# A change to a kernel

A Trainium2 kernel in raw Bass. Each change is traced through the code before it is run; then its result is given, and at the end why.

## The inputs

From the reference program:

~~~python
kernel_name = 'mk_gnn_ffn_d1_gnn_r8_256db6'
~~~

The reference program's inputs, by name, type and shape:

~~~text
x: float32 [2500, 256]
src: int32 [80000]
dst: int32 [80000]
L0_gnn_W: float32 [4, 256, 64]
L0_gnn_a_src: float32 [4, 64]
L0_gnn_a_dst: float32 [4, 64]
L0_ffn_gamma: float32 [256]
L0_ffn_beta: float32 [256]
L0_ffn_Wr: float32 [256, 8]
L0_ffn_br: float32 [8]
L0_ffn_W1: float32 [8, 256, 512]
L0_ffn_b1: float32 [8, 512]
L0_ffn_W2: float32 [8, 512, 256]
L0_ffn_b2: float32 [8, 256]
~~~

## The kernel

This version passes the check below. Parts that the changes do not touch are left out, as marked.

~~~python
import concourse.bass as bass
from concourse import mybir
from contextlib import ExitStack
class Chain:
    def __init__(self, eng, sem):
        self.eng, self.sem, self.done, self.trip, self.per_trip, self.base = eng, sem, 0, 0, 0, 0
    def link(self, ins):
        self.done += 1
        ins.then_inc(self.sem, 1)
        self.eng.wait_ge(self.sem, self.done + self.trip * self.per_trip)
    def enter(self, trip, per_trip):
        self.trip, self.per_trip, self.base = trip, per_trip, self.done
    def leave(self, trips):
        assert self.done - self.base == self.per_trip, (self.done - self.base, self.per_trip)
        self.done = self.base + trips * self.per_trip
        self.trip, self.per_trip = 0, 0
def gat_moe_kernel(nc, x, src, dst, gnn_w, a_src, a_dst, gamma, beta, wr, br, w1, b1, w2, b2, out):
    fp32, bf16, i32 = mybir.dt.float32, mybir.dt.bfloat16, mybir.dt.int32
    ALU = mybir.AluOpType
    ACT = mybir.ActivationFunctionType
    AX = mybir.AxisListType
    P = 128
    N, F = x.shape
    H, _, FO = gnn_w.shape
    HF = H * FO
    KF = F // P
    E = src.shape[0]
    TPR = 5
    RL = TPR * P
    Q = E // RL
    assert Q * RL == E and Q <= P
    NB = (N + P - 1) // P
    LASTB = N - (NB - 1) * P
    CHUNKS = E // P
    G = (CHUNKS + 2 * NB - 1) // 2
    NT = 2 * G
    PH = 32
    NPH = (NT + PH - 1) // PH
    TG = (NPH * PH + P - 1) // P
    TABT = TG * P
    RING = 128
    AHEAD = 80
    SUB = P // PH
    KINDS = 3
    BT = 8
    GB = BT // 2
    NBAT = NT // BT
    PB = PH // BT
    assert NT % BT == 0 and CHUNKS * P == E and RING % PH == 0 and H * PH == P
    MW = HF + H
    NE, _, HID = w1.shape
    FC = HID // P
    BS = 256
    BM = BS // P
    TOP = 2
    NBLK = (TOP * N + NE * (BS - 1)) // BS
    EG = (N + BS - 1) // BS
    BIG = 1e38
    EPS = 1e-5
    h_tab = nc.dram_tensor("h_tab", (NB * P, MW), fp32).ap()
    ed_tab = nc.dram_tensor("ed_tab", (TABT * P + NB * P, H), fp32).ap()
    ed_parts = ed_tab[0:TABT * P, :].rearrange("(t i r) h -> i t (r h)", i=SUB, r=PH)
    ds_tab = nc.dram_tensor("ds_tab", (CHUNKS, 2 * P), i32).ap()
    rs_tab = nc.dram_tensor("rs_tab", (TABT, P), fp32).ap()
    chain_tab = nc.dram_tensor("chain_tab", (2, 1 + TABT * SUB), fp32).ap()
    z_tab = nc.dram_tensor("z_tab", (NB * P, F), fp32).ap()
    ys_tab = nc.dram_tensor("ys_tab", (TOP * NB * P + NBLK * BS, F), fp32).ap()
    NH = NBLK * BM
    dst_rows = dst.rearrange("(q j) -> q j", q=Q)
# ... lines 70 to 72 left out
    with ctx:
        def sb(name, shape, dt=fp32):
            return ctx.enter_context(nc.sbuf_tensor(name, shape, dt))
        def sem(name):
            return ctx.enter_context(nc.semaphore(name))
        psum = ctx.enter_context(nc.psum_tensor("psum", [P, 8, 512], fp32))
        bank = [psum[:, i, :] for i in range(8)]
        ring = sb("ring", [P, RING, MW])
        ring_flat = ring[:, :, :].rearrange("p s w -> p (s w)")
        used = [0]
        def early(width, dt=fp32):
            a = ring_flat[:, used[0]:used[0] + width]
            used[0] += width
            return a if dt == fp32 else a.bitcast(dt)
        xs0 = early(NB * F).rearrange("p (b f) -> p b f", b=NB)
        xT0 = early(4 * F).rearrange("p (u b k n) -> p u b k n", u=2, b=2, k=KF)
        h_stage = early(4 * MW).rearrange("p (u b f) -> p u b f", u=2, b=2)
        wide = HF + 2 * H
        w_ext = early(KF * wide).rearrange("p (k w) -> p k w", k=KF)
        a_bc = early(2 * HF).rearrange("p (s f) -> p s f", s=2)
        w_tmp = early(2 * HF).rearrange("p (s f) -> p s f", s=2)
        q_tmp = early(NB * Q).rearrange("p (b q) -> p b q", b=NB)
        diag = early(Q)
        ends_i = early(1, i32)
        ends_f = early(1)
        drow = early(NB * RL, i32).rearrange("p (u j) -> p u j", u=NB)
        brow = early(RL, i32)
        lay = early(TG * 2 * P, i32).rearrange("p (g e) -> p g e", g=TG)
        lay_d, lay_s = lay[:, :, 0:P], lay[:, :, P:2 * P]
        D_f, s_f = (early(TG * P).rearrange("p (g e) -> p g e", g=TG) for _ in range(2))
        RS_rows = early(TG * P).rearrange("p (g e) -> p g e", g=TG)
        flags = early(2 * TG * SUB).rearrange("p (n g i) -> p n g i", n=2, g=TG)
        first_key, last_key = early(TG + 1), early(TG)
        bigs = early(NPH * PH)
        cols = early(2 * TG).rearrange("p (n g) -> p n g", n=2)
        row_src = early(P)
        shift = early(P)
        corner = early(P)
        st0 = early(NB * 6).rearrange("p (b s) -> p b s", s=6)
        mean, rstd, sm1, sm2, qn, node_id, node_half = (early(NB) for _ in range(7))
        qi = early(NB, i32)
        start = early(NB + 1)
        qb, qbm, cnt, S_col, p128 = (early(1) for _ in range(5))
        qbi = early(1, i32)
        diagS = early(NB + 1)
        S_r, lo_c, hi_c, nt, T2, off = (early(NB + 1) for _ in range(6))
        S_i, lo_i, hi_i, nt_i = (early(NB + 1, i32) for _ in range(4))
        d_off, full = early(NB), early(NB)
        tile_id, blk_of, chunk, pad, d_sub, key = (early(TG) for _ in range(6))
        chunk_i = early(TG, i32)
# ... lines 123 to 129 left out
        X, seeds = sb("X", [P, 2, P]), sb("seeds", [P, 2, P])
        runs = sb("runs", [P, KINDS, P])
        TB = sb("TB", [P, 2, P])
# ... lines 133 to 135 left out
        OHB = 4
# ... lines 137 to 141 left out
        ident = sb("ident", [P, P])
        ones = sb("ones", [P, P])
        iota_f = sb("iota_f", [P, P])
# ... lines 145 to 147 left out
        KH = KINDS * H
        at_links = [0]
        def link_row(width, rows_=PH):
            a = links[0:rows_, at_links[0]:at_links[0] + width]
            at_links[0] += width
            return a
# ... lines 154 to 168 left out
        NCOL = NE * FC + 2 * KF
# ... lines 170 to 201 left out
        FREED = (RING - PH) * MW
# ... lines 203 to 210 left out
        PAIRS = TOP * NB
# ... lines 212 to 216 left out
        CH = 10
# ... lines 218 to 222 left out
        def over_x(width):
            a = x_again_flat[:, parts[0]:parts[0] + width]
            parts[0] += width
            assert parts[0] <= NB * F
            return a
        w1_now = over_x(2 * KF * HID).rearrange("p (u k h) -> p u k h", u=2, k=KF)
        XB = 4
# ... lines 230 to 234 left out
        OUT_SET = 4
        yA = xn1
        yB = w1_all.rearrange("p e w -> p (e w)")[:, 0:NB * F].rearrange("p (b f) -> p b f", b=NB)
        lane_oh = shared[:, 0:PAIRS * P // 2].bitcast(bf16).rearrange("p (i n) -> p i n", i=PAIRS)
        col_oh = exA_flat[:, 0:PAIRS * NH].bitcast(bf16).rearrange("p (i s c) -> p i s c", i=PAIRS, s=2)
        assert used[0] <= RING * MW, used
        s_const, s_pool, s_dve = sem("s_const"), sem("s_pool"), sem("s_dve")
        x_in, w_in, a_in, ends_in = (sem(n) for n in ("x_in", "w_in", "a_in", "ends_in"))
        pads_set, bigs_set, ed_filled = sem("pads_set"), sem("bigs_set"), sem("ed_filled")
        row_diag, row_ends, q_ready = sem("row_diag"), sem("row_ends"), sem("q_ready")
        qb_ready, half_ready, counted, ds_put = (sem(n) for n in ("qb_ready", "half_ready", "counted", "ds_put"))
        brow_in, S_diag, S_done = sem("brow_in"), sem("S_diag"), sem("S_done")
        chunks_ready, lay_in = sem("chunks_ready"), sem("lay_in")
        lay_ready, lay_T, lay_copied = sem("lay_ready"), sem("lay_T"), sem("lay_copied")
        cols_T, row_made, rows_in = sem("cols_T"), sem("row_made"), sem("rows_in")
        rs_stored, rs_in = sem("rs_stored"), sem("rs_in")
        rows_got = [sem(f"rows_got{u}") for u in range(NB)]
        var_ready, std_ready = sem("var_ready"), sem("std_ready")
        X_SETS = ((0, NB),)
        wext_ready = sem("wext_ready")
        xn_ready, xT_done, xT_copied, h_done, h_copied = (
            sem(n) for n in ("xn_ready", "xT_done", "xT_copied", "h_done", "h_copied"))
        h_stored = [sem(f"h_stored{u}") for u in range(2)]
# ... lines 258 to 275 left out
        NSUM = len(sums)
# ... lines 277 to 279 left out
        SETS = ((0, 4), (4, 12), (12, NB))
# ... lines 281 to 298 left out
        block = ctx.enter_context(nc.Block())
        def numbers(engine, table, first, count, lo, hi):
            return nc.values_load_multi_w_load_instructions(
                table[0:1, first:first + count], engines=[engine], min_val=lo, max_val=hi,
                skip_runtime_bounds_check_because="counts of a path that is bounded by its construction")[1]
        NCONST = 9
        LAYOUT_AT = (6, 7, 8)
        @block.sync
        def _(sp):
            with nc.allow_non_contiguous_dma(reason="one element a row"):
                sp.dma_start(ends_i[0:Q, :], dst_rows[:, RL - 1:RL]).then_inc(ends_in, 16)
            ds_rows = ds_tab.rearrange("c (n p) -> c n p", n=2)
            for n, chunks in enumerate((dst_chunks, src_chunks)):
                sp.dma_start(ds_rows[:, n, :], chunks).then_inc(ds_put, 16)
            sp.wait_ge(pads_set, 1)
            full = (NB - 1) * P
            sp.dma_start(xs0[:, 0:NB - 1, :], x[0:full, :].rearrange("(b p) f -> p b f", p=P))\
              .then_inc(x_in, 16)
            sp.dma_start(xs0[0:LASTB, NB - 1, :], x[full:N, :]).then_inc(x_in, 16)
            for k in range(KF):
                sp.dma_start(w_ext[:, k, 0:HF].rearrange("p (h o) -> p h o", h=H),
                             gnn_w[:, k * P:(k + 1) * P, :].rearrange("h f o -> f h o"))\
                  .then_inc(w_in, 16)
            for s, a in enumerate((a_src, a_dst)):
                sp.dma_start(a_bc[:, s, :], a.rearrange("h o -> (h o)").partition_broadcast(P))\
                  .then_inc(a_in, 16)
            sp.wait_ge(bigs_set, 1)
            fill = ed_tab[0:NPH * PH * P, :].rearrange("(p a) h -> p (a h)", p=P)
# ... lines 327 to 346 left out
            def load_chain(f):
                if f >= 2:
                    sp.wait_ge(gates_made, f - 1)
                first = f * PH * SUB
                sp.dma_start(goes[f % 2][:, 0:P], chain_tab[0, first:first + P].partition_broadcast(PH))\
                  .then_inc(chain_in[f % 2], 16)
                sp.dma_start(goes[f % 2][:, P:2 * P + 1], chain_tab[1, first:first + P + 1].partition_broadcast(PH))\
                  .then_inc(chain_in[f % 2], 16)
            def load_X(f):
                if f >= 2:
                    sp.wait_ge(seeds_laid, f - 1)
                for i in range(SUB):
                    sp.dma_start(X[i * PH:(i + 1) * PH, f % 2, :], ed_parts[i, f * PH:(f + 1) * PH, :])\
                      .then_inc(X_in[f % 2], 16)
# ... lines 361 to 376 left out
            def rows_of(table, first, lo, hi):
                return table[first + lo * P:first + hi * P, :].rearrange("(b p) f -> p b f", p=P)
            def load_w2(e):
                sp.dma_start(w2_all[:, e, :, :], w2[e, :, :].rearrange("(c p) f -> p c f", p=P))\
                  .then_inc(w2_in, 16)
# ... lines 382 to 416 left out
        def _(pool):
            for m in (ident, shift, corner):
                pool.memset(m[:, :], 0.0).then_inc(s_pool, 1)
            pool.memset(ones[:, :], 1.0).then_inc(s_const, 1)
            pool.wait_ge(s_pool, 3)
            for m, base, mult, width in ((ident, 0, 1, P), (shift, -1, 1, P), (corner, P - 1, P, P)):
                pool.affine_select(out=m[:, :], in_=m[:, :], compare_op=ALU.not_equal, fill=1.0,
                                   base=base, pattern=[[-1, width]], channel_multiplier=mult)\
                    .then_inc(s_const, 1)
            for t, pattern, mult in ((iota_f, [[1, P]], 0), (pcol, [[1, 1]], 1), (p128, [[1, 1]], P),
                                     (node_id, [[P, NB]], 1), (tile_id, [[P, TG]], 1)):
                pool.iota(t[:, :], pattern=pattern, base=0, channel_multiplier=mult,
                          allow_small_or_imprecise_dtypes=True).then_inc(s_const, 1)
            pool.wait_ge(qb_ready, 1)
            pool.indirect_dma_start(
                out=brow, out_offset=None, in_=dst_rows,
                in_offset=bass.IndirectOffsetOnAxis(ap=qbi[:, 0:1], axis=0)).then_inc(brow_in, 16)
            pool.wait_ge(q_ready, 1)
            for b in range(NB):
                pool.indirect_dma_start(
                    out=drow[:, b, :], out_offset=None, in_=dst_rows,
                    in_offset=bass.IndirectOffsetOnAxis(ap=qi[:, b:b + 1], axis=0)).then_inc(rows_got[b], 16)
            pool.wait_ge(chunks_ready, 1)
            pool.wait_ge(ds_put, 32)
            for g in range(TG):
                pool.indirect_dma_start(
                    out=lay[:, g, :], out_offset=None, in_=ds_tab,
                    in_offset=bass.IndirectOffsetOnAxis(ap=chunk_i[:, g:g + 1], axis=0)).then_inc(lay_in, 16)
            pool.wait_ge(spos_ready, 1)
            pool.wait_ge(ed_filled, 16 * H)
            for b in range(NB):
                if b % 2 == 0:
                    pool.wait_ge(e_copied, b // 2 + 1)
                pool.indirect_dma_start(
                    out=ed_tab, out_offset=bass.IndirectOffsetOnAxis(ap=spos[:, b:b + 1], axis=0),
                    in_=e_node[:, b, H:2 * H], in_offset=None).then_inc(ed_put, 16)
            pool.wait_ge(h_stored[0], 16 * ((NB // 2 + 1) // 2))
            pool.wait_ge(h_stored[1], 16 * (NB // 2 // 2))
# ... lines 455 to 466 left out
            def fetch_slots(j):
                u = j % XB
                if j >= XB:
                    pool.wait_ge(xsT_done, j - XB + 1)
                for m in range(BM):
                    pool.indirect_dma_start(
                        out=xs_in[:, u, m, :], out_offset=None, in_=z_tab,
                        in_offset=bass.IndirectOffsetOnAxis(ap=node_ix[:, BM * j + m:BM * j + m + 1], axis=0))\
                        .then_inc(xs_got[u], 16)
            def put_slots(j):
                u = j % 2
                pool.wait_ge(y_ready, j + 1)
                for m in range(BM):
                    pool.indirect_dma_start(
                        out=ys_tab,
                        out_offset=bass.IndirectOffsetOnAxis(ap=dest_ix[:, BM * j + m:BM * j + m + 1], axis=0),
                        in_=y_out[:, u, m, :], in_offset=None).then_inc(y_put[u], 16)
            pool.wait_ge(where_ready, 1)
            pool.wait_ge(z_stored, 16 * len(SETS))
# ... lines 486 to 488 left out
                if j and j + XB - 1 < NBLK:
                    fetch_slots(j + XB - 1)
                put_slots(j)
        @block.tensor
        def _(pe):
            pe.wait_ge(s_const, NCONST)
            pe.wait_ge(row_diag, 1)
            pe.matmul(bank[7][:, 0:Q], ones[0:Q, :], diag[0:Q, :], start=True, stop=True)\
              .then_inc(row_ends, 1)
            pe.wait_ge(S_diag, 1)
            pe.matmul(bank[7][:, Q:Q + NB + 1], ones[0:NB + 1, :], diagS[0:NB + 1, :], start=True, stop=True)\
              .then_inc(S_done, 1)
            def transposes(i):
                pe.wait_ge(xn_ready, 2 * i + 2)
                if i >= 2:
                    pe.wait_ge(xT_copied, i - 1)
                for b in range(2):
                    for k in range(KF):
                        last = pe.transpose(bank[i % 2][:, (b * KF + k) * P:(b * KF + k + 1) * P],
                                            xs0[:, 2 * i + b, k * P:(k + 1) * P], ident[:, :])
                last.then_inc(xT_done, 1)
            def project(i):
                pe.wait_ge(xT_copied, i + 1)
                if i >= 2:
                    pe.wait_ge(h_copied, i - 1)
                for b in range(2):
                    for k in range(KF):
                        last = pe.matmul(bank[2 + 2 * (i % 2) + b][:, 0:wide], xT0[:, i % 2, b, k, :],
                                         w_ext[:, k, :], start=(k == 0), stop=(k == KF - 1))
                last.then_inc(h_done, 1)
            def layout_T(n):
                if n == 0:
                    pe.wait_ge(lay_ready, 1)
                else:
                    pe.wait_ge(lay_copied, (1, 3)[n - 1])
                for m in range(4):
                    g = 4 * n + m
                    rows_of_tiles = D_f[:, g, :] if g < TG else s_f[:, g - TG, :]
                    last = pe.transpose(soft[:, m * P:(m + 1) * P], rows_of_tiles, ident[:, :])
                last.then_inc(lay_T, 1)
# ... lines 529 to 545 left out
            def factor(f):
                pe.wait_ge(oh_row_ready, f)
                if f > 1:
                    pe.wait_ge(fac_used, f - 1)
                return pe.matmul(soft[:, 0:H], oh_row[:, :], fm1[:, :], start=True, stop=True)
            def batch(n):
                pe.wait_ge(weighed, n + 1)
                pe.wait_ge(oh_made, n + 1)
                for g in range(GB):
                    G_at = n * GB + g
                    if G_at >= NSUM:
                        pe.wait_ge(flushed, G_at - NSUM + 1)
                    for r in range(2):
                        t = n * BT + 2 * g + r
                        pe.matmul(sums[G_at % NSUM][:, 0:MW], dst_oh[:, n % OHB, 2 * g + r, :],
                                  ring[:, t % RING, :], start=(r == 0), stop=(r == 1))
                pe.drain().then_inc(batch_done, 1)
# ... lines 563 to 583 left out
            def nodes_T(i):
                pe.wait_ge(x1_made, 1 + sum(2 * i + 2 > hi for _, hi in SETS))
                if i >= 2:
                    pe.wait_ge(xT1_copied, i - 1)
                for b in range(2):
                    for k in range(KF):
                        last = pe.transpose(bank[i % 2][:, (k * 2 + b) * P:(k * 2 + b + 1) * P],
                                            acc[:, 2 * i + b, k * P:(k + 1) * P], ident[:, :])
                last.then_inc(xT1_done, 1)
            def router(i):
                pe.wait_ge(xT1_copied, i + 1)
                for b in range(2):
                    at = (2 * i + b) * NE
                    for k in range(KF):
                        last = pe.matmul(bank[2][:, at:at + NE], xT1[:, i % 2, k, b, :], wr_g[:, k, :],
                                         start=(k == 0), stop=(k == KF - 1))
                last.then_inc(logits_done, 1)
# ... lines 601 to 621 left out
            def slots_T(j):
                u = j % 2
                pe.wait_ge(xs_got[j % XB], 16 * BM * (j // XB + 1))
                if j >= 2:
                    pe.wait_ge(xsT_copied, KF * (j - 1))
                for k in range(KF):
                    for m in range(BM):
                        last = pe.transpose(bank[u][:, k * BS + m * P:k * BS + (m + 1) * P],
                                            xs_in[:, j % XB, m, k * P:(k + 1) * P], ident[:, :])
                last.then_inc(xsT_done, 1)
# ... lines 632 to 664 left out
                if j + 2 < NBLK:
                    slots_T(j + 2)
                layer_2(j)
        @block.scalar
        def _(act):
            def count(b):
                act.wait_ge(rows_got[b], 16)
                act.activation(drow[:, b, :], drow[:, b, :], ACT.Sign, scale=-1.0, bias=node_half[:, b:b + 1],
                               accum_out=start[:, b:b + 1]).then_inc(counted, 1)
            def x_root(n):
                lo, hi = X_SETS[n]
                act.wait_ge(var_ready, n + 1)
                act.activation(rstd[:, lo:hi], sm1[:, lo:hi], ACT.Sqrt).then_inc(std_ready, 1)
            def turned(i):
                act.wait_ge(xT_done, i + 1)
                if i >= 2:
                    act.wait_ge(h_done, i - 1)
                act.activation(xT0[:, i % 2, :, :, :].rearrange("p b k n -> p (b k n)"), bank[i % 2],
                               ACT.Copy).then_inc(xT_copied, 1)
            act.wait_ge(half_ready, 1)
            for b in range(NB):
                count(b)
            x_root(0)
            def layout_copies(n):
                act.wait_ge(lay_T, n + 1)
                width = NPH * PH
                if n == 0:
                    act.activation(Dcol[:, 0:4 * P], soft, ACT.Copy).then_inc(lay_copied, 1)
                elif n == 1:
                    act.activation(Dcol[:, 4 * P:width], soft[:, 0:width - 4 * P], ACT.Copy)\
                       .then_inc(lay_copied, 1)
                    act.activation(srcP[:, 0:2 * P], soft[:, 2 * P:4 * P], ACT.Copy).then_inc(lay_copied, 1)
                else:
                    act.activation(srcP[:, 2 * P:width], soft[:, 0:width - 2 * P], ACT.Copy)\
                       .then_inc(lay_copied, 1)
            turned(0)
            for i in range(NB // 2):
# ... lines 702 to 707 left out
                if i >= 2:
                    act.wait_ge(h_stored[i % 2], 16 * (i // 2))
                act.activation(h_stage[:, i % 2, :, :], two[:, :, 0:MW], ACT.Copy).then_inc(h_copied, 1)
                if i in LAYOUT_AT:
                    layout_copies(LAYOUT_AT.index(i))
# ... lines 713 to 716 left out
            def one_hots(n):
                if n >= OHB:
                    act.wait_ge(batch_done, n - OHB + 1)
                for k in range(BT):
                    t = n * BT + k
                    last = act.activation(dst_oh[:, n % OHB, k, :], iota_f[:, :], ACT.Square, scale=-1.0,
                                          bias=Dcol[:, t:t + 1])
                last.then_inc(squared, 1)
                act.wait_ge(squared, n + 1)
                batch = dst_oh[:, n % OHB, :, :].rearrange("p t d -> p (t d)")
                act.activation(batch, batch, ACT.Relu, scale=-1.0, bias=ones[:, 0:1]).then_inc(oh_made, 1)
            def lay_seeds(f):
                act.wait_ge(X_in[f % 2], 16 * SUB * (f // 2 + 1))
                if f >= 2:
                    act.wait_ge(z_ready, f - 1)
                act.activation(seeds[:, f % 2, :].rearrange("p (h r) -> p h r", h=H),
                               X[:, f % 2, :].rearrange("p (r h) -> p h r", h=H), ACT.Copy).then_inc(seeds_laid, 1)
            def exponents(f):
                act.wait_ge(z_ready, f + 1)
                if f:
                    act.wait_ge(turned_w, f)
                act.activation(Ex[:, :], Z[:, :], ACT.Exp).then_inc(ex_ready, 1)
                if f:
                    act.wait_ge(gap_made, f)
                    act.activation(fm[:, :], old[:, :], ACT.Exp).then_inc(fac_made, 1)
            act.wait_ge(rs_in, 16 * SUB)
            act.activation(RS_all[:, :, 0:P].rearrange("p f (h r) -> p f h r", h=H),
                           rs_part.unsqueeze(2).broadcast_to([P, NPH, H, PH]), ACT.Copy).then_inc(rs_laid, 1)
            act.wait_ge(lay_copied, 4)
            act.wait_ge(rows_read, 1)
# ... lines 747 to 765 left out
            def root(n):
                lo, hi = SETS[n]
                act.wait_ge(var_ready, n + 1 + len(X_SETS))
                act.activation(rstd1[:, lo:hi], tmp1[:, lo:hi], ACT.Sqrt).then_inc(std_ready, 1)
            def normalise(n):
                act.wait_ge(norm_ready, n + 1)
                for b in range(*SETS[n]):
                    act.activation(xn1[:, b, :], acc[:, b, 0:HF], ACT.Identity, scale=rstd1[:, b:b + 1],
                                   bias=shift1[:, b:b + 1]).then_inc(normed, 1)
            def nodes_T(lo, hi):
                for i in range(lo, hi):
                    act.wait_ge(xT1_done, i + 1)
                    if i >= 2:
                        act.wait_ge(logits_done, i - 1)
                    act.activation(xT1[:, i % 2, :, :, :].rearrange("p k b n -> p (k b n)"), bank[i % 2],
                                   ACT.Copy).then_inc(xT1_copied, 1)
            nodes_T(0, 5)
            root(0)
# ... lines 784 to 795 left out
            for n in range(1, PAIRS // CH, 2):
# ... lines 797 to 801 left out
                of = lane_oh[:, n * CH:(n + 1) * CH, :].rearrange("p i n -> p (i n)")
                act.activation(of, of, ACT.Relu, scale=-1.0, bias=ones[:, 0:1]).then_inc(lanes_made, 1)
            act.activation(fm[:, :], fm[:, :], ACT.Gelu)
            def hidden(j, u, first=False):
                e = act.value_load(blk_e[0:1, bass.ds(j, 1)], min_val=0, max_val=NE - 1)
                if not first:
                    act.wait_ge(l2_done, j - 1)
                for c in range(FC):
                    if c % 2 == 0:
                        act.wait_ge(l1_done, FC // 2 * j + c // 2 + 1)
                    act.activation(hT[:, u, c, :],
                                   bank[2 + 2 * u + c // 2][:, c % 2 * BS:(c % 2 + 1) * BS], ACT.Gelu,
                                   bias=b1_T[:, bass.ds(e * FC + c, 1)]).then_inc(gelu_done, 1)
            act.wait_ge(pos_ready, 1)
            act.wait_ge(b1_T_ready, 1)
# ... lines 817 to 834 left out
        def _(v):
            c = Chain(v, s_dve)
            v.memset(xs0[:, NB - 1, :], 0.0).then_inc(pads_set, 1)
            v.memset(bigs, -BIG).then_inc(bigs_set, 1)
            for t in (part_ends, C):
                v.memset(t[:, :], 0.0)
            v.memset(A_row[:, 0:1], -BIG)
            v.memset(D_row[:, P:P + 1], -BIG)
            v.memset(RS_all[:, :, P:P + 1], -BIG)
            v.wait_ge(ends_in, 16)
            c.link(v.tensor_copy(ends_f[0:Q, :], ends_i[0:Q, :]))
            v.wait_ge(s_const, NCONST)
            v.tensor_scalar(diag[0:Q, :], ident[0:Q, 0:Q], ends_f[0:Q, 0:1], None, ALU.mult)\
             .then_inc(row_diag, 1)
            v.wait_ge(row_ends, 1)
            c.link(v.tensor_scalar(q_tmp[:, 0, :], bank[7][:, 0:Q], p128[:, 0:1], None,
                                   ALU.is_lt, ALU.add, accum_out=qb[:, 0:1]))
            c.link(v.tensor_scalar(qbm[:, :], qb[:, :], float(Q - 1), None, ALU.min))
            v.tensor_copy(qbi[:, :], qbm[:, :]).then_inc(qb_ready, 1)
            c.link(v.tensor_tensor(q_tmp, bank[7][:, 0:Q].unsqueeze(1).broadcast_to([P, NB, Q]),
                                   node_id[:, :].unsqueeze(2).broadcast_to([P, NB, Q]), ALU.is_lt))
            c.link(v.tensor_reduce(qn[:, :], q_tmp, AX.X, ALU.add))
            c.link(v.tensor_scalar(qn[:, :], qn[:, :], float(Q - 1), None, ALU.min))
            v.tensor_copy(qi[:, :], qn[:, :]).then_inc(q_ready, 1)
            v.tensor_scalar(node_half, node_id, -0.5, None, ALU.add).then_inc(half_ready, 1)
            v.wait_ge(brow_in, 16)
            c.link(v.tensor_scalar(brow, brow, p128[:, 0:1], None, ALU.is_lt, ALU.add, accum_out=cnt[:, 0:1]))
            c.link(v.scalar_tensor_tensor(S_col[:, :], qbm[:, :], float(RL), cnt[:, :], ALU.mult, ALU.add))
            v.tensor_scalar(diagS[0:NB + 1, :], ident[0:NB + 1, 0:NB + 1], S_col[0:NB + 1, 0:1], None, ALU.mult)\
             .then_inc(S_diag, 1)
            v.wait_ge(S_done, 1)
            c.link(v.tensor_copy(S_r, bank[7][:, Q:Q + NB + 1]))
            c.link(v.tensor_copy(S_i, S_r))
            c.link(v.tensor_scalar(lo_i, S_i, 7, None, ALU.arith_shift_right))
# ... lines 869 to 893 left out
            c.link(v.scalar_tensor_tensor(key, blk_of, 4096.0, d_sub, ALU.mult, ALU.add))
            v.wait_ge(x_in, 32)
            def x_stats(lo, hi):
                of = slice(lo, hi)
                for b in range(lo, hi):
                    last = v.bn_stats(st0[:, b, :], xs0[:, b, :])
                c.link(last)
                c.link(v.tensor_tensor(mean[:, of], st0[:, of, 1], st0[:, of, 4], ALU.add))
                c.link(v.tensor_scalar(mean[:, of], mean[:, of], 0.5, None, ALU.mult))
                c.link(v.tensor_tensor(sm1[:, of], st0[:, of, 1], st0[:, of, 4], ALU.subtract))
                c.link(v.tensor_tensor(sm1[:, of], sm1[:, of], sm1[:, of], ALU.mult))
                c.link(v.tensor_tensor(sm2[:, of], st0[:, of, 2], st0[:, of, 5], ALU.add))
                c.link(v.scalar_tensor_tensor(sm1[:, of], sm1[:, of], F / 4.0, sm2[:, of], ALU.mult, ALU.add))
                v.tensor_scalar(sm1[:, of], sm1[:, of], 1.0 / F, EPS, ALU.mult, ALU.add).then_inc(var_ready, 1)
            def x_normal(lo, hi):
                for b in range(lo, hi):
                    v.tensor_scalar(xs0[:, b, :], xs0[:, b, :], mean[:, b:b + 1], rstd[:, b:b + 1],
                                    ALU.subtract, ALU.mult).then_inc(xn_ready, 1)
            x_stats(0, NB)
            v.wait_ge(w_in, 16 * KF)
            v.wait_ge(a_in, 32)
            for k in range(KF):
                for s in range(2):
                    c.link(v.tensor_tensor(w_tmp[:, s, :], w_ext[:, k, 0:HF], a_bc[:, s, :], ALU.mult))
                c.link(v.tensor_reduce(
                    w_ext[:, k, HF:wide], w_tmp.rearrange("p s (h o) -> p (s h) o", h=H), AX.X, ALU.add))
            v.nop().then_inc(wext_ready, 1)
            v.wait_ge(counted, NB)
            c.link(v.memset(start[:, NB:NB + 1], float(E)))
            c.link(v.tensor_scalar(start[:, 0:NB], start[:, 0:NB], 0.5, 0.5 * RL, ALU.mult, ALU.add))
            c.link(v.scalar_tensor_tensor(start[:, 0:NB], qn[:, :], float(RL), start[:, 0:NB],
                                          ALU.mult, ALU.add))
            v.nop().then_inc(start_ready, 1)
            v.wait_ge(std_ready, 1)
            c.link(v.reciprocal(rstd[:, :], rstd[:, :]))
            x_normal(0, 4)
            v.wait_ge(next_done, 1)
# ... lines 931 to 935 left out
            c.link(v.tensor_tensor(sm1[:, :], sm1[:, :], sm2[:, :], ALU.mult))
            v.tensor_tensor(spos[:, :], sm1[:, :], start[:, 0:NB], ALU.add).then_inc(spos_ready, 1)
            x_normal(4, NB)
            v.wait_ge(lay_in, 16 * TG)
# ... lines 940 to 962 left out
            c.link(v.tensor_tensor(flags[:, 1, :, SUB - 1], bank[7][:, 400:400 + TG], last_key, ALU.is_equal))
            v.tensor_scalar(flags, flags, 1.0, BIG, ALU.subtract, ALU.mult).then_inc(flags_made, 1)
            v.wait_ge(flags_made, 1)
            v.wait_ge(spos_ready, 1)
# ... lines 967 to 972 left out
            def flush(n):
                blks = numbers(mybir.EngineType.DVE, blk_i, n * GB, GB, 0, NB - 1)
                v.wait_ge(batch_done, n + 1)
                for g in range(GB):
                    a = acc[:, bass.ds(blks[g], 1), :].rearrange("p b w -> p (b w)")
                    v.tensor_tensor(a, a, sums[(n * GB + g) % NSUM][:, 0:MW], ALU.add).then_inc(flushed, 1)
                    v.wait_ge(flushed, n * GB + g + 1)
            def gates(f):
                w, before, behind = goes[f % 2][:, 0:P], goes[f % 2][:, P:2 * P], goes[f % 2][:, P + 1:2 * P + 1]
                v.wait_ge(chain_in[f % 2], 32 * (f // 2 + 1))
                v.tensor_tensor(gF, w, before, ALU.add)
                v.tensor_tensor(gB, w, behind, ALU.add)
                v.tensor_scalar(cF, before, mF[:, 0:1], None, ALU.mult)
                v.tensor_scalar(cB, behind, mB[:, 0:1], None, ALU.mult).then_inc(gates_made, 1)
                v.wait_ge(seeds_laid, f + 1)
                c.link(v.tensor_tensor_scan(runs[:, 2, :], RS_all[:, f, 0:P], seeds[:, f % 2, :], -BIG,
                                            ALU.add, ALU.max))
                v.wait_ge(gates_made, f + 1)
            def weights(f):
# ... lines 992 to 1024 left out
                c.link(v.scalar_tensor_tensor(TB[:, :, :], TB[:, :, :], 0.2, TB[:, :, :], ALU.mult, ALU.max))
                v.tensor_tensor(Z[:, :], es, top, ALU.subtract).then_inc(z_ready, 1)
                if f:
                    c.link(v.scalar_tensor_tensor(old[:, :], old[:, :], 0.2, old[:, :], ALU.mult, ALU.max))
                    v.tensor_tensor(old[:, :], old[:, :], top[0:1, 0::PH], ALU.subtract).then_inc(gap_made, 1)
                    v.tensor_scalar(oh_row[:, :], iota_f[0:1, :], d_first[:, f:f + 1], None, ALU.is_equal)
                c.link(v.tensor_copy(A_row[0:KH, 0:1], A_row[0:KH, P:P + 1]))
            def factor(f):
                if f:
                    v.wait_ge(fac_made, f)
                    v.tensor_scalar(fm1[:, :], fm[:, :], -1.0, None, ALU.add).then_inc(oh_row_ready, 1)
            def turn(f):
                v.wait_ge(ex_ready, f + 1)
                v.transpose(exP[:, f % 2, :], Ex[:, :]).then_inc(turned_w, 1)
            def rescale(f):
                blk = numbers(mybir.EngineType.DVE, blk_i, f * PH // 2, 1, 0, NB - 1)[0]
                v.tensor_scalar(fac[:, :], soft[:, 0:H], 1.0, None, ALU.add).then_inc(fac_used, 1)
                v.wait_ge(fac_used, f)
                num = acc[:, bass.ds(blk, 1), 0:HF].rearrange("p b (h o) -> p (b h) o", h=H)
                den = acc[:, bass.ds(blk, 1), HF:MW].rearrange("p b h -> p (b h)")
                v.tensor_tensor(num, num, fac[:, :].unsqueeze(2).broadcast_to([P, H, FO]), ALU.mult)
                c.link(v.tensor_tensor(den, den, fac[:, :], ALU.mult))
            def weigh(n):
                f, t0 = n // PB, n * BT
                at, of = t0 % RING, t0 % PH
                if n % PB == 0:
                    v.wait_ge(turned_w, f + 1)
                ex = exP[:, f % 2, :].rearrange("p (h t) -> p t h", h=H)[:, of:of + BT, :]
                msg = ring[:, at:at + BT, 0:HF].rearrange("p t (h o) -> p t h o", h=H)
                v.tensor_tensor(msg, msg, ex.unsqueeze(3).broadcast_to([P, BT, H, FO]), ALU.mult)
                v.tensor_copy(ring[:, at:at + BT, HF:MW], ex).then_inc(weighed, 1)
# ... lines 1056 to 1110 left out
            def sum_x(n):
                lo, hi = SETS[n]
                of = slice(lo, hi)
                c.link(v.tensor_tensor(x1_h[:, of, :, :], x1_h[:, of, :, :],
                                       rden[:, of, :].unsqueeze(3).broadcast_to([P, hi - lo, H, FO]), ALU.mult))
                v.wait_ge(x_again_in[n], 48 if hi == NB else 16)
                v.scalar_tensor_tensor(x1[:, of, :], x1[:, of, :], 0.0, x_again[:, of, :], ALU.max, ALU.add)\
                 .then_inc(x1_made, 1)
# ... lines 1119 to 1134 left out
            def scales(n):
                of = slice(*SETS[n])
                v.wait_ge(std_ready, n + 1 + len(X_SETS))
                c.link(v.reciprocal(rstd1[:, of], rstd1[:, of]))
                v.scalar_tensor_tensor(shift1[:, of], mean1[:, of], -1.0, rstd1[:, of],
                                       ALU.mult, ALU.mult).then_inc(norm_ready, 1)
# ... lines 1141 to 1159 left out
            def each_b(t):
                return t.unsqueeze(1).broadcast_to([P, NB, NE])
            def each_e(t):
                return t.unsqueeze(2).broadcast_to([P, NB, NE])
# ... lines 1164 to 1170 left out
            for top, oh in ((top1, oh_a), (top2, oh_b)):
# ... lines 1172 to 1176 left out
                if oh is oh_a:
                    c.link(v.scalar_tensor_tensor(lg, oh, -BIG, lg, ALU.mult, ALU.add))
            v.tensor_tensor(tmp1, top2, top1, ALU.subtract).then_inc(gap_ready, 1)
            c.link(v.tensor_tensor(mask, oh_a, oh_b, ALU.add))
            v.tensor_tensor(mask, mask, each_e(valid), ALU.mult).then_inc(mask_ready, 1)
# ... lines 1182 to 1245 left out
            def pick_w1(j, u):
                e = v.value_load(blk_e[0:1, bass.ds(j, 1)], min_val=0, max_val=NE - 1)
                v.tensor_copy(w1_now[:, u, :, :].rearrange("p k h -> p (k h)"),
                              w1_all[:, bass.ds(e, 1), :].rearrange("p e w -> p (e w)"))\
                 .then_inc(w1_picked, 1)
            def turned_copy(j, u):
                v.wait_ge(xsT_done, j + 1)
                for k in range(KF):
                    v.tensor_scalar(xsT[:, u, k, :], bank[u][:, k * BS:(k + 1) * BS], gamma_col[:, k:k + 1],
                                    beta_col[:, k:k + 1], ALU.mult, ALU.add).then_inc(xsT_copied, 1)
            def add_b2(j, u, n, first=False):
                e = v.value_load(blk_e[0:1, bass.ds(j, 1)], min_val=0, max_val=NE - 1)
                v.wait_ge(l2_done, j + 1)
                if not first:
                    v.wait_ge(y_put[u], 16 * BM * n)
                v.tensor_tensor(y_out[:, u, :, :], bank[6 + u][:, :].rearrange("p (m f) -> p m f", m=BM),
                                b2_bc[:, bass.ds(e, 1), :].broadcast_to([P, BM, F]), ALU.add)\
                 .then_inc(y_ready, 1)
# ... lines 1264 to 1302 left out
_INS = ["x", "src", "dst", "L0_gnn_W", "L0_gnn_a_src", "L0_gnn_a_dst", "L0_ffn_gamma", "L0_ffn_beta",
        "L0_ffn_Wr", "L0_ffn_br", "L0_ffn_W1", "L0_ffn_b1", "L0_ffn_W2", "L0_ffn_b2"]
def kernel(**inputs):
# ... lines 1306 to 1311 left out
    for name in _INS:
        a = _np.ascontiguousarray(inputs[name])
        arrays[f"in_{name}"] = a
        args.append(nc.dram_tensor(f"in_{name}", a.shape, _mybir.dt.from_np(a.dtype), kind="ExternalInput").ap())
    x = inputs["x"]
    args.append(nc.dram_tensor("out", x.shape, _mybir.dt.from_np(_np.dtype("float32")), kind="ExternalOutput").ap())
# ... lines 1318 to 1321 left out
~~~

## The check

Each version is built for the chip and then run in the instruction-level simulator with its race detector on. The run must end, and the outputs must be finite and agree with the reference within bounds. A version can fail by a data race, a semaphore race, a deadlock, NaN or inf, wrong values, a read of memory that it has not written, or a refusal by the build. The simulator fills memory that was never written with NaN and refuses most reads of bytes that still belong to an earlier tile.

## Change 1, to the kernel above

~~~diff
--- before.py
+++ after.py
@@ -91,12 +91,15 @@
         w_ext = early(KF * wide).rearrange("p (k w) -> p k w", k=KF)
         a_bc = early(2 * HF).rearrange("p (s f) -> p s f", s=2)
         w_tmp = early(2 * HF).rearrange("p (s f) -> p s f", s=2)
-        q_tmp = early(NB * Q).rearrange("p (b q) -> p b q", b=NB)
-        diag = early(Q)
-        ends_i = early(1, i32)
-        ends_f = early(1)
-        drow = early(NB * RL, i32).rearrange("p (u j) -> p u j", u=NB)
-        brow = early(RL, i32)
+        drow = early(NB * RL).rearrange("p (u j) -> p u j", u=NB)
+        brow = early(RL)
+        d_now, d_prev, d_low = (early(RL, i32) for _ in range(3))
+        part_hi, part_lo = (early(RL // 2, bf16) for _ in range(2))
+        one_b = early(1, bf16)
+        step = early(NB * P // 2, bf16).rearrange("p (b n) -> p b n", b=NB)
+        step_b = early((NB + 2) // 2, bf16)[:, 0:NB + 1]
+        end_prev, prev_b = early(1), early(NB + 1)
+        assert NB * P <= 1 << 14
         lay = early(TG * 2 * P, i32).rearrange("p (g e) -> p g e", g=TG)
         lay_d, lay_s = lay[:, :, 0:P], lay[:, :, P:2 * P]
         D_f, s_f = (early(TG * P).rearrange("p (g e) -> p g e", g=TG) for _ in range(2))
@@ -109,11 +112,9 @@
         shift = early(P)
         corner = early(P)
         st0 = early(NB * 6).rearrange("p (b s) -> p b s", s=6)
-        mean, rstd, sm1, sm2, qn, node_id, node_half = (early(NB) for _ in range(7))
-        qi = early(NB, i32)
+        mean, rstd, sm1, sm2, node_id, node_half = (early(NB) for _ in range(6))
         start = early(NB + 1)
-        qb, qbm, cnt, S_col, p128 = (early(1) for _ in range(5))
-        qbi = early(1, i32)
+        qbm, cnt, S_col, p128 = (early(1) for _ in range(4))
         diagS = early(NB + 1)
         S_r, lo_c, hi_c, nt, T2, off = (early(NB + 1) for _ in range(6))
         S_i, lo_i, hi_i, nt_i = (early(NB + 1, i32) for _ in range(4))
@@ -239,16 +240,15 @@
         col_oh = exA_flat[:, 0:PAIRS * NH].bitcast(bf16).rearrange("p (i s c) -> p i s c", i=PAIRS, s=2)
         assert used[0] <= RING * MW, used
         s_const, s_pool, s_dve = sem("s_const"), sem("s_pool"), sem("s_dve")
-        x_in, w_in, a_in, ends_in = (sem(n) for n in ("x_in", "w_in", "a_in", "ends_in"))
+        x_in, w_in, a_in, dst_in = (sem(n) for n in ("x_in", "w_in", "a_in", "dst_in"))
         pads_set, bigs_set, ed_filled = sem("pads_set"), sem("bigs_set"), sem("ed_filled")
-        row_diag, row_ends, q_ready = sem("row_diag"), sem("row_ends"), sem("q_ready")
-        qb_ready, half_ready, counted, ds_put = (sem(n) for n in ("qb_ready", "half_ready", "counted", "ds_put"))
-        brow_in, S_diag, S_done = sem("brow_in"), sem("S_diag"), sem("S_done")
+        low_ready, low_made, steps_made, S_rows = (sem(n) for n in ("low_ready", "low_made", "steps_made", "S_rows"))
+        rows_made, half_ready, counted, ds_put = (sem(n) for n in ("rows_made", "half_ready", "counted", "ds_put"))
+        S_diag, S_done = sem("S_diag"), sem("S_done")
         chunks_ready, lay_in = sem("chunks_ready"), sem("lay_in")
         lay_ready, lay_T, lay_copied = sem("lay_ready"), sem("lay_T"), sem("lay_copied")
         cols_T, row_made, rows_in = sem("cols_T"), sem("row_made"), sem("rows_in")
         rs_stored, rs_in = sem("rs_stored"), sem("rs_in")
-        rows_got = [sem(f"rows_got{u}") for u in range(NB)]
         var_ready, std_ready = sem("var_ready"), sem("std_ready")
         X_SETS = ((0, NB),)
         wext_ready = sem("wext_ready")
@@ -302,11 +302,12 @@
                 table[0:1, first:first + count], engines=[engine], min_val=lo, max_val=hi,
                 skip_runtime_bounds_check_because="counts of a path that is bounded by its construction")[1]
         NCONST = 9
+        row_bufs = [psum[:, 2 * u:2 * u + 2, :].rearrange("p b n -> p (b n)") for u in range(3)]
         LAYOUT_AT = (6, 7, 8)
         @block.sync
         def _(sp):
-            with nc.allow_non_contiguous_dma(reason="one element a row"):
-                sp.dma_start(ends_i[0:Q, :], dst_rows[:, RL - 1:RL]).then_inc(ends_in, 16)
+            sp.dma_start(d_now[0:Q, :], dst_rows).then_inc(dst_in, 16)
+            sp.dma_start(d_prev[1:Q, :], dst_rows[0:Q - 1, :]).then_inc(dst_in, 16)
             ds_rows = ds_tab.rearrange("c (n p) -> c n p", n=2)
             for n, chunks in enumerate((dst_chunks, src_chunks)):
                 sp.dma_start(ds_rows[:, n, :], chunks).then_inc(ds_put, 16)
@@ -427,15 +428,6 @@
                                      (node_id, [[P, NB]], 1), (tile_id, [[P, TG]], 1)):
                 pool.iota(t[:, :], pattern=pattern, base=0, channel_multiplier=mult,
                           allow_small_or_imprecise_dtypes=True).then_inc(s_const, 1)
-            pool.wait_ge(qb_ready, 1)
-            pool.indirect_dma_start(
-                out=brow, out_offset=None, in_=dst_rows,
-                in_offset=bass.IndirectOffsetOnAxis(ap=qbi[:, 0:1], axis=0)).then_inc(brow_in, 16)
-            pool.wait_ge(q_ready, 1)
-            for b in range(NB):
-                pool.indirect_dma_start(
-                    out=drow[:, b, :], out_offset=None, in_=dst_rows,
-                    in_offset=bass.IndirectOffsetOnAxis(ap=qi[:, b:b + 1], axis=0)).then_inc(rows_got[b], 16)
             pool.wait_ge(chunks_ready, 1)
             pool.wait_ge(ds_put, 32)
             for g in range(TG):
@@ -492,12 +484,25 @@
         @block.tensor
         def _(pe):
             pe.wait_ge(s_const, NCONST)
-            pe.wait_ge(row_diag, 1)
-            pe.matmul(bank[7][:, 0:Q], ones[0:Q, :], diag[0:Q, :], start=True, stop=True)\
-              .then_inc(row_ends, 1)
-            pe.wait_ge(S_diag, 1)
-            pe.matmul(bank[7][:, Q:Q + NB + 1], ones[0:NB + 1, :], diagS[0:NB + 1, :], start=True, stop=True)\
-              .then_inc(S_done, 1)
+            def rows_of_blocks(steps, into, n):
+                for lo, hi in ((0, 512), (512, RL)):
+                    pe.matmul(into[0:n, lo:hi], steps, part_hi[0:Q, lo:hi], start=True, stop=False)
+                    last = pe.matmul(into[0:n, lo:hi], steps, part_lo[0:Q, lo:hi], start=False, stop=True)
+                return last
+            pe.wait_ge(steps_made, 1)
+            pe.wait_ge(low_made, 1)
+            pe.matmul(row_bufs[2][0:NB + 1, RL:RL + 1], step_b[0:Q, :], one_b[0:Q, 0:1], start=True, stop=True)
+            rows_of_blocks(step_b[0:Q, :], row_bufs[2], NB + 1).then_inc(S_rows, 1)
+            for b in range(NB):
+                pe.wait_ge(steps_made, 2 if b < 4 else 3)
+                if b == 2:
+                    pe.wait_ge(S_diag, 1)
+                    pe.matmul(bank[7][:, Q:Q + NB + 1], ones[0:NB + 1, :], diagS[0:NB + 1, :], start=True, stop=True)\
+                      .then_inc(S_done, 1)
+                if b >= 3:
+                    pe.wait_ge(counted, b - 2)
+                pe.matmul(bank[6][:, b:b + 1], step[0:Q, b, :], one_b[0:Q, 0:1], start=True, stop=True)
+                rows_of_blocks(step[0:Q, b, :], row_bufs[b % 3], P).then_inc(rows_made, 1)
             def transposes(i):
                 pe.wait_ge(xn_ready, 2 * i + 2)
                 if i >= 2:
@@ -668,8 +673,8 @@
         @block.scalar
         def _(act):
             def count(b):
-                act.wait_ge(rows_got[b], 16)
-                act.activation(drow[:, b, :], drow[:, b, :], ACT.Sign, scale=-1.0, bias=node_half[:, b:b + 1],
+                act.wait_ge(rows_made, b + 1)
+                act.activation(drow[:, b, :], row_bufs[b % 3][:, 0:RL], ACT.Sign, scale=-1.0, bias=node_half[:, b:b + 1],
                                accum_out=start[:, b:b + 1]).then_inc(counted, 1)
             def x_root(n):
                 lo, hi = X_SETS[n]
@@ -681,6 +686,8 @@
                     act.wait_ge(h_done, i - 1)
                 act.activation(xT0[:, i % 2, :, :, :].rearrange("p b k n -> p (b k n)"), bank[i % 2],
                                ACT.Copy).then_inc(xT_copied, 1)
+            act.wait_ge(low_ready, 1)
+            act.activation(part_lo[0:Q, :], d_low[0:Q, :], ACT.Copy).then_inc(low_made, 1)
             act.wait_ge(half_ready, 1)
             for b in range(NB):
                 count(b)
@@ -841,25 +848,29 @@
             v.memset(A_row[:, 0:1], -BIG)
             v.memset(D_row[:, P:P + 1], -BIG)
             v.memset(RS_all[:, :, P:P + 1], -BIG)
-            v.wait_ge(ends_in, 16)
-            c.link(v.tensor_copy(ends_f[0:Q, :], ends_i[0:Q, :]))
+            v.memset(one_b, 1.0)
+            c.link(v.memset(d_prev[0:1, :], 0))
+            v.wait_ge(dst_in, 32)
+            c.link(v.tensor_tensor(d_now[0:Q, :], d_now[0:Q, :], d_prev[0:Q, :], ALU.subtract))
+            v.tensor_scalar(d_low[0:Q, :], d_now[0:Q, :], 63, None, ALU.bitwise_and).then_inc(low_ready, 1)
             v.wait_ge(s_const, NCONST)
-            v.tensor_scalar(diag[0:Q, :], ident[0:Q, 0:Q], ends_f[0:Q, 0:1], None, ALU.mult)\
-             .then_inc(row_diag, 1)
-            v.wait_ge(row_ends, 1)
-            c.link(v.tensor_scalar(q_tmp[:, 0, :], bank[7][:, 0:Q], p128[:, 0:1], None,
-                                   ALU.is_lt, ALU.add, accum_out=qb[:, 0:1]))
-            c.link(v.tensor_scalar(qbm[:, :], qb[:, :], float(Q - 1), None, ALU.min))
-            v.tensor_copy(qbi[:, :], qbm[:, :]).then_inc(qb_ready, 1)
-            c.link(v.tensor_tensor(q_tmp, bank[7][:, 0:Q].unsqueeze(1).broadcast_to([P, NB, Q]),
-                                   node_id[:, :].unsqueeze(2).broadcast_to([P, NB, Q]), ALU.is_lt))
-            c.link(v.tensor_reduce(qn[:, :], q_tmp, AX.X, ALU.add))
-            c.link(v.tensor_scalar(qn[:, :], qn[:, :], float(Q - 1), None, ALU.min))
-            v.tensor_copy(qi[:, :], qn[:, :]).then_inc(q_ready, 1)
+            c.link(v.tensor_tensor(end_prev[0:Q, :], d_prev[0:Q, RL - 1:RL], ident[0:Q, 0:1], ALU.subtract))
+            c.link(v.tensor_scalar(prev_b[0:Q, :], iota_f[0:Q, 0:NB + 1], -float(P), end_prev[0:Q, 0:1],
+                                   ALU.mult, ALU.add))
+            v.tensor_scalar(step_b[0:Q, :], prev_b[0:Q, :], 0.0, None, ALU.is_lt)
+            v.wait_ge(low_ready, 1)
+            v.tensor_tensor(part_hi[0:Q, :], d_now[0:Q, :], d_low[0:Q, :], ALU.subtract).then_inc(steps_made, 1)
+            for lo, hi in ((0, 4), (4, NB)):
+                v.tensor_tensor(step[0:Q, lo:hi, :], iota_f[0:Q, :].unsqueeze(1).broadcast_to([Q, hi - lo, P]),
+                                prev_b[0:Q, lo:hi].unsqueeze(2).broadcast_to([Q, hi - lo, P]), ALU.is_gt)\
+                 .then_inc(steps_made, 1)
             v.tensor_scalar(node_half, node_id, -0.5, None, ALU.add).then_inc(half_ready, 1)
-            v.wait_ge(brow_in, 16)
-            c.link(v.tensor_scalar(brow, brow, p128[:, 0:1], None, ALU.is_lt, ALU.add, accum_out=cnt[:, 0:1]))
-            c.link(v.scalar_tensor_tensor(S_col[:, :], qbm[:, :], float(RL), cnt[:, :], ALU.mult, ALU.add))
+            v.wait_ge(S_rows, 1)
+            nS = NB + 1
+            c.link(v.tensor_scalar(brow[0:nS, :], row_bufs[2][0:nS, 0:RL], p128[0:nS, 0:1], None,
+                                   ALU.is_lt, ALU.add, accum_out=cnt[0:nS, 0:1]))
+            c.link(v.tensor_scalar(qbm[0:nS, :], row_bufs[2][0:nS, RL:RL + 1], -1.0, float(RL), ALU.add, ALU.mult))
+            c.link(v.tensor_tensor(S_col[0:nS, :], qbm[0:nS, :], cnt[0:nS, :], ALU.add))
             v.tensor_scalar(diagS[0:NB + 1, :], ident[0:NB + 1, 0:NB + 1], S_col[0:NB + 1, 0:1], None, ALU.mult)\
              .then_inc(S_diag, 1)
             v.wait_ge(S_done, 1)
@@ -920,8 +931,8 @@
             v.nop().then_inc(wext_ready, 1)
             v.wait_ge(counted, NB)
             c.link(v.memset(start[:, NB:NB + 1], float(E)))
-            c.link(v.tensor_scalar(start[:, 0:NB], start[:, 0:NB], 0.5, 0.5 * RL, ALU.mult, ALU.add))
-            c.link(v.scalar_tensor_tensor(start[:, 0:NB], qn[:, :], float(RL), start[:, 0:NB],
+            c.link(v.tensor_scalar(start[:, 0:NB], start[:, 0:NB], 0.5, -0.5 * RL, ALU.mult, ALU.add))
+            c.link(v.scalar_tensor_tensor(start[:, 0:NB], bank[6][:, 0:NB], float(RL), start[:, 0:NB],
                                           ALU.mult, ALU.add))
             v.nop().then_inc(start_ready, 1)
             v.wait_ge(std_ready, 1)
~~~

### Trace

1. The diff, hunk by hunk.
- Ring carve-up: `q_tmp`, `diag`, `ends_i`, `ends_f` go. `drow` and `brow` become fp32. `d_now`, `d_prev`, `d_low`, `part_hi`, `part_lo`, `one_b`, `step`, `step_b`, `end_prev`, `prev_b` come.
- Small tiles: `qn`, `qi`, `qb`, `qbi` go.
- Semaphores: `ends_in`, `row_diag`, `row_ends`, `q_ready`, `qb_ready`, `brow_in`, `rows_got` go. `dst_in`, `low_ready`, `low_made`, `steps_made`, `S_rows`, `rows_made` come.
- `row_bufs[u]`: PSUM banks 2u and 2u+1, u = 0..2.
- Sync: two loads of `dst_rows`. Pool: the row gathers go.
- Tensor: step matmuls into banks 0 to 6. Scalar: `part_lo`, and `count` reads PSUM.
- Vector: differences, steps, S from PSUM, `start` from `bank[6]`.

2. Sizes. `layout_T` and `layout_copies` fit TG = 6. `SETS`, `LAYOUT_AT` and CH fit NB = 20. RL = 640, F = 256, H = 4, MW = 260 and Q near 125 are consistent with the rest.

3. Arithmetic. Row 0 of `d_prev` is zero, so the differences telescope: summing those with step 1 gives the row of the last q whose predecessor end is below the node. `end_prev` for q = 0 is 0 - `ident[0,0]` = -1, so row 0 always counts. For q ≥ 1 it is the end of row q-1. `prev_b` = end_prev - 128·b, and `is_gt` asks n > end_prev - 128b, which is node > end. `step_b` uses `is_lt 0.0`, the same test for n = 0. The count is the old clamped qn plus 1, at most Q.

4. Does bf16 lose bits? Sorted dst, which the old row search also needed, makes differences non-negative; the assert bounds them by 16384. `bitwise_and` 63 gives a low part of at most 63. The rest is a multiple of 64 with quotient below 256, which fits 8 significant bits. Both parts are exact, and sums are fp32 in PSUM.

5. `start`. Old: 0.5·sum + 0.5·RL + qn·RL. New: 0.5·sum - 0.5·RL + (qn+1)·RL. Equal. For S: `qbm` = (count - 1)·640, plus `cnt` of elements below 128p. The value equals the old one; `S_col` is read only at rows 0:NB+1 in the printed lines.

6. PSUM accumulation. For S, column 640 of `row_bufs[2]` is bank 5, column 128, written with `start=True`. Then the slice 512:640 opens bank 5 again with `start=True`. Does that destroy column 128? The Trainium skill's PSUM page says such a matmul clears bits over the bank, not data; nothing accumulates into column 128 later, so its value stays. The same holds for `bank[6][:, b:b + 1]`, one single-matmul group per b. Each hi/lo pair closes before the next opens, and each slice lies in one bank.

7. PSUM reuse by hand. S uses banks 4 and 5; the vector engine reads them after `S_rows` 1. b = 0 uses banks 0,1 and b = 1 banks 2,3, both with `steps_made` 2. b = 2 returns to 4,5 but first waits `S_diag` 1, incremented after the linked `brow`, `qbm` and `S_col`, so both PSUM reads are complete. b = 3 waits `counted` 1, the finish of `count(0)` on banks 0,1. b = 10 waits 8, `count(7)`, and 10 % 3 = 7 % 3 = 1. b = 19 waits 17, `count(16)`, both slot 1. Every reuse is behind its reader.

8. Neighbours in PSUM. Bank 7 receives S inside b = 2 and is read after `S_done`. Bank 6 is read by the vector engine after `counted` NB, hence after `rows_made` NB; the column matmul precedes that one on a queue whose matmuls complete in program order. Might the tensor engine rewrite bank 6 during that read? Transposes go to banks 0,1 and wait `xn_ready`, raised after the linked read of `bank[6]`. The bank of `soft` is on a left-out line, but `layout_T(0)` waits `lay_ready`, whose increment should follow the printed `lay_in` wait on the vector queue, past that linked read. The same `xn_ready` wait comes after all counts, so banks 0 to 5 are free by then.

9. Waits. Vector waits `dst_in` 32, both loads in full, so sharing one semaphore is harmless. `low_ready` releases scalar, which raises `low_made`. Tensor has `steps_made` 1 and `low_made` 1 and raises `S_rows`. Before waiting `S_rows`, vector has already raised `steps_made` to 3 and `half_ready`, so scalar can count. Tensor at b = 2 needs `S_diag`, which needs only `S_rows`. Vector then needs `S_done`, issued in b = 2 without any count. No cycle. Pool loses its two waits together with their producers; `chunks_ready` comes from vector as before.

10. Unsignalled writes. `step_b` and `one_b` carry no increment themselves; the later `part_hi` instruction carries `steps_made`. The vector skill page says the next operation does not start until the pipe empties, and the queue is FIFO, so completion of `part_hi` covers earlier writes from that engine. Reads on the vector engine itself are linked: `d_now`, `end_prev`, `prev_b`; `d_low` by `v.wait_ge(low_ready, 1)`. `memset(d_prev[0:1, :])` is linked and on a partition that the load of 1:Q does not touch.

11. Legality. `step[0:Q, b, :]` is bf16 [Q,128] against bf16 parts with K = Q from partition 0. Moving widths are 512, 128 and 1. Vector instructions have at most one PSUM tensor; all SBUF inputs start at partition 0. The scalar engine reads 640 contiguous fp32 of PSUM. `early(1, bf16)` gives two bf16 columns, and `one_b[0:Q, 0:1]` uses the first. No narrow write goes to PSUM. Elementwise bf16 outputs do not accumulate.

12. Space, in words of 33280. New: 1920 + 640 + 1 + 1280 + 11 + 1 + 21 = 3874. Removed: 2500 + 125 + 2 + 40 + 2 = 2669. Growth is 1205, about 4.7 KiB. Printed carves sum to about 31600, which leaves about 1680 words, or 6.6 KiB; lines 123 to 129 may carve more and are left out, so the total cannot be formed.

13. Ring overlap. `drow` now spans words 8736 to 21536. AHEAD = 80 slots reach word 20800, still inside `drow`. If the first gathers are those 80 slots, they meet only buffers dead once `h_stored` is reached. The new tiles from 22176 to 26050 are last read by the row matmuls, also before that. `lay` and later tiles move upward, away from the early slots. Gather lines are partly left out.

14. Removed names. No printed line still uses `qn`, `qi`, `qb`, `q_tmp`, `ends_f` or `rows_got`. `node_half` and `p128` keep their writers.

15. Weighing. Arithmetic, bank rotation and the wait graph all close. The riskiest new access is b = 2 rewriting banks 4 and 5 after the vector reads, closed by `pe.wait_ge(S_diag, 1)`. What remains is the ring total through left-out carves. The forecast is a pass.

Verdict before the run: it passes the check (chance of passing: 87 in 100).

### Result

The version passed the check.

## Why change 1 passed

A near version failed with a data race:

~~~text
RaceCondition: Single-core race (core 0)
READ(ring) without proper synchronization with prior op WRITE(ring) which is DVE instruction #8, but this READ is only synchronized with DVE instructions through #0.
Prior Instruction I-7854 : DVE Memset out=[dt.int32@ring_set+22816:[[33280, 1], [1, 640]]] mode=Const constant=0 
Current Instruction I-7857 : DVE TensorTensor wait:S[dst_in]>=32 out=[dt.int32@ring_set+22176:[[33280, 125], [1, 640]]] in=[dt.int32@ring_set+22176:[[33280, 125], [1, 640]], dt.int32@ring_set+22816:[[33280, 125], [1, 640]]] op=AluOpType.subtract  update:S[s_dve]++1
~~~

From that version to this one (the hunks that bear on the fault; 5 others are left out):

~~~diff
--- before.py
+++ after.py
@@ -849,6 +849,6 @@
             v.memset(D_row[:, P:P + 1], -BIG)
             v.memset(RS_all[:, :, P:P + 1], -BIG)
-            v.memset(d_prev[0:1, :], 0)
             v.memset(one_b, 1.0)
+            c.link(v.memset(d_prev[0:1, :], 0))
             v.wait_ge(dst_in, 32)
             c.link(v.tensor_tensor(d_now[0:Q, :], d_now[0:Q, :], d_prev[0:Q, :], ALU.subtract))
~~~

The easiest place to break is row 0 of `d_prev`. No load writes it: the second load fills only `d_prev[1:Q, :]`. The vector engine's memset makes it, and the subtract on the same queue reads it. `c.link(v.memset(d_prev[0:1, :], 0))` increments `s_dve` and waits, so the subtract follows a completed write.

The near version had a bare `v.memset(d_prev[0:1, :], 0)`, and `v.wait_ge(dst_in, 32)` covered only the two loads. Its message names that pair: memset I-7854 on ring word 22816, one row of 640, and TensorTensor I-7857, which waits only on `S[dst_in]>=32`. Recounting the carves puts `d_now` at 22176 and `d_prev` at 22816, matching.

The deciding rule comes from the message, and the Trainium skill's vector page agrees in kind: program order on one engine does not make a read after a write safe. That page also measures one intervening instruction as removing the staleness. The `one_b` memset intervened there, so harm on a chip from this pair is not run and doubtful.

Five other hunks between the two versions are not printed. What they change, and whether any of it alone would have failed, is not shown.

The trace in hindsight. The forecast was right. Step 10 decided it: the `d_prev` memset is "linked and on a partition that the load of 1:Q does not touch". Step 15 ranked the banks 4 and 5 rewrite as riskiest, while the near run failed at the memset.

Step 10, "so completion of `part_hi` covers earlier writes", does not follow from the sentence cited: the page calls that flush "not a data-visibility fence" and says an instruction not held starts earlier.

Recounts agree: 22176 to 26050, 3874 less 2669 is 1205, printed carves 31597 of 33280, Q = 125.

Steps 8, 12 and 13 rested partly on left-out lines: the bank of `soft`, unseen carves, the gathers. The pass settles these for the simulator only.

To carry over. When a buffer comes to be filled partly by DMA and partly by a memset on the vector engine that reads it, check that a wait that covers the memset, or an explicit drain, stands before the read: here the DMA's wait did not cover it, since the loads were issued without waiting for the memset.
